# A change to a kernel

A Trainium2 kernel in raw Bass. Each change is traced through the code before it is run; then its result is given, and at the end why.

## The inputs

From the reference program:

~~~python
kernel_name = 'mk_gnn_preln_d2_gnn_r32_72d554'
~~~

The reference program's inputs, by name, type and shape:

~~~text
x: float32 [3125, 256]
src: int32 [53125]
dst: int32 [53125]
edge_attr_64: float32 [53125, 64]
L0_gnn_W1: float32 [64, 256]
L0_gnn_b1: float32 [256]
L0_gnn_W2: float32 [256, 256]
L0_gnn_b2: float32 [256]
L0_gnn_U1: float32 [512, 256]
L0_gnn_c1: float32 [256]
L0_gnn_U2: float32 [256, 256]
L0_gnn_c2: float32 [256]
L1_gnn_W_in: float32 [256, 256]
L1_gnn_b_in: float32 [256]
L1_gnn_W_out: float32 [256, 256]
L1_gnn_b_out: float32 [256]
~~~

## The kernel

This version passes the check below. Parts that the changes do not touch are left out, as marked.

~~~python
import concourse.bass as bass
from concourse import mybir
from contextlib import ExitStack
FP32 = mybir.dt.float32
FP16 = mybir.dt.float16
BF16 = mybir.dt.bfloat16
I32 = mybir.dt.int32
U32 = mybir.dt.uint32
ALU = mybir.AluOpType
ACT = mybir.ActivationFunctionType
AX = mybir.AxisListType
N_NODES = 3125
N_EDGES = 53125
D = 256
R = 64
P = 125
NT = N_NODES // P
EC = N_EDGES // P
NSTEPS = 6
# ... lines 20 to 27 left out
NW = TG * GW
CHK = 114
SLOT = 25
NCH = EC // SLOT
Q = 25
NPATCH = N_NODES // Q
PPB = P // Q
PW = 4
KEYS = NT * Q
MAGIC = 1.5 * 2.0 ** 23
# ... lines 38 to 43 stand in the diff
        self.eng, self.sem, self.n = eng, sem, 0
    def __call__(self, ins):
        self.n += 1
        ins.then_inc(self.sem, 1)
        self.eng.wait_ge(self.sem, self.n)
def prepare(nc, t, x, src, dst, h_dram):
    with ExitStack() as ctx:
        sb = lambda n, s, d: ctx.enter_context(nc.sbuf_tensor(n, s, d))
        sem = lambda n: ctx.enter_context(nc.semaphore(n))
# ... lines 53 to 59 left out
        after = sb("after", [CHK, (N_EDGES - 1) // CHK], I32)
# ... lines 61 to 63 left out
        bucket_h = sb("bucket_h", [P, EC], FP16)
        hot = sb("hot", [P, NT, EC], FP16)
        pick = sb("pick", [P, 2 * NT - 1], FP16)
# ... lines 67 to 71 left out
        made, chain, var_ready, std_ready, norm_ready, h_ready, h_out = (
            sem(n) for n in ("made", "prep_chain", "var_ready", "std_ready", "norm_ready", "h_ready", "h_out"))
        ids_in, next_in, hot_made, histogram, falls_ready, groups_ready, ends_set, passed_ready, rows_set = (
            sem(n) for n in ("ids_in", "next_in", "hot_made", "histogram", "falls_ready", "groups_ready", "ends_set",
                             "passed_ready", "rows_set"))
        XC = 5
        x_in = [sem(f"x_in{c}") for c in range(NT // XC)]
        block = ctx.enter_context(nc.Block())
        @block.sync
        def _(sp):
            sp.dma_start(t.dst_i[:, :], dst.rearrange("(p c) -> p c", p=P)).then_inc(ids_in, 16)
            sp.dma_start(here[:, :], dst[0:N_EDGES - 1].rearrange("(p c) -> p c", p=CHK)).then_inc(next_in, 16)
            sp.dma_start(after[:, :], dst[1:N_EDGES].rearrange("(p c) -> p c", p=CHK)).then_inc(next_in, 16)
            x_v = x.rearrange("(n p) d -> p n d", p=P)
            for c in range(NT // XC):
                sp.dma_start(xs[:, c * XC:(c + 1) * XC, :], x_v[:, c * XC:(c + 1) * XC, :]).then_inc(x_in[c], 16)
            h_v = h_dram.rearrange("(n p) d -> p n d", p=P)
            for c in range(NT // XC):
                sp.wait_ge(h_ready, c + 1)
                sp.dma_start(h_v[:, c * XC:(c + 1) * XC, :], hs[:, c * XC:(c + 1) * XC, :]).then_inc(h_out, 16)
            sp.wait_ge(h_out, 16 * (NT // XC))
# ... lines 93 to 111 left out
        def _(pe):
            pe.wait_ge(made, 10)
            for b in range(NT):
                pe.wait_ge(hot_made, b + 2)
                last = nc.tensor.matmul(ps_hot[0:NT, 0:EC], pick[:, NT - 1 - b:2 * NT - 1 - b], hot[:, b, :],
                                        start=(b == 0), stop=(b == NT - 1))
            last.then_inc(histogram, 1)
            pe.wait_ge(falls_ready, 1)
            nc.tensor.matmul(ps[:, 8:9], t.ones[0:CHK, :], falls[:, :], start=True, stop=True)
            pe.wait_ge(groups_ready, 1)
            nc.tensor.matmul(ps[:, 0:1], t.before[0:NT, :], groups, start=True, stop=True).then_inc(ends_set, 1)
            pe.wait_ge(passed_ready, 1)
            nc.tensor.matmul(ps_row[:, 0:2 * NG], t.ones[0:NT - 1, :], passed[0:NT - 1, :, :].rearrange("p a g -> p (a g)"),
                             start=True, stop=True).then_inc(rows_set, 1)
        @block.scalar
        def _(act):
            act.wait_ge(var_ready, 1)
            nc.scalar.activation(rstd[:, :], nmr[:, :], ACT.Sqrt).then_inc(std_ready, 1)
            act.wait_ge(norm_ready, 1)
            for n in range(NT):
                last = nc.scalar.activation(hs[:, n, :], xs[:, n, :], ACT.Relu, bias=nmr[:, n:n + 1],
                                            scale=rstd[:, n:n + 1])
                if n % XC == XC - 1:
                    last.then_inc(h_ready, 1)
        @block.vector
        def _(dve):
            link = Link(dve, chain)
# ... lines 139 to 145 left out
            link(v.tensor_scalar(bucket[:, :], t.dst_f[:, :], -float(P // 2), 1.0 / P, ALU.add, ALU.mult))
# ... lines 147 to 164 left out
            v.scalar_tensor_tensor(out=nmr[:, :], in0=mv[:, :, 0], scalar=-1.0, in1=rstd[:, :],
                                   op0=ALU.mult, op1=ALU.mult).then_inc(norm_ready, 1)
# ... lines 167 to 170 left out
            v.tensor_scalar(groups, groups, MAGIC, None, ALU.subtract).then_inc(groups_ready, 1)
# ... lines 172 to 175 left out
            v.tensor_scalar(passed[:, 1, :], t.cols[0:NT, 0:NG], end, spare, ALU.is_ge, ALU.mult).then_inc(passed_ready, 1)
# ... lines 177 to 186 left out
def edge_sort(nc, t, src, attr, in_order):
    with ExitStack() as ctx:
        sb = lambda n, s, d: ctx.enter_context(nc.sbuf_tensor(n, s, d))
        sem = lambda n: ctx.enter_context(nc.semaphore(n))
# ... lines 191 to 205 left out
        ids_in, chain, filled, passed, counted, totals = (
            sem("s_" + n) for n in ("ids_in", "chain", "filled", "passed", "counted", "totals"))
        attr_in = [sem("attr_in0"), sem("attr_in1")]
        scattered = [sem("scattered0"), sem("scattered1")]
# ... lines 210 to 212 left out
        block = ctx.enter_context(nc.Block())
        @block.sync
        def _(sp):
            def load(c, q, turn):
                if turn is not None:
                    sp.wait_ge(scattered[q], turn * SENT)
                sp.dma_start(attrs[:, q, :, :], attr_v[:, c, :, :]).then_inc(attr_in[q], 16)
            with sp.If(sp.value_load(t.unsorted[0:1, 0:1], min_val=0, max_val=N_EDGES) > 0):
                sp.dma_start(src_i[:, :], src.rearrange("(p c) -> p c", p=P)).then_inc(ids_in, 16)
                load(0, 0, None)
                load(1, 1, None)
                with sp.Fori(1, HALVES) as k:
                    load(2 * k, 0, k)
                    load(2 * k + 1, 1, k)
                load(NCH - 1, 0, HALVES)
        @block.gpsimd
        def _(pool):
            pool.memset(t.gate_cell[:, :], 0.0).then_inc(passed, 1)
            def scatter(q, turn):
# ... lines 232 to 234 left out
                for s in range(SLOT):
                    at = slot_pos[:, q, s:s + 1].bitcast(U32)
# ... lines 237 to 248 left out
        def _(pe):
            with pe.If(pe.value_load(t.unsorted[0:1, 0:1], min_val=0, max_val=N_EDGES) > 0):
                pe.wait_ge(counted, 1)
                nc.tensor.matmul(ps[:, 0:NPATCH], t.before[0:P, :], cnt[:, :], start=True, stop=True)
                nc.tensor.matmul(ps[:, 128:128 + NPATCH], t.ones[0:P, :], cnt[:, :], start=True, stop=True).then_inc(totals, 1)
        @block.vector
        def _(dve):
# ... lines 256 to 263 left out
            with dve.If(dve.value_load(t.unsorted[0:1, 0:1], min_val=0, max_val=N_EDGES) > 0):
# ... lines 265 to 277 left out
                dve.sem_inc(counted, 1)
# ... lines 279 to 284 left out
                with dve.Fori(0, NPATCH) as b:
# ... lines 286 to 289 left out
                    v.tensor_tensor(hot[:, :], hot[:, :], rank[:, :], ALU.mult).then_inc(chain, 1)
# ... lines 291 to 306 left out
def need(eng, sem, value):
    if not isinstance(value, int) or value > 0:
        eng.wait_ge(sem, value)
# ... lines 310 to 322 left out
def split_row(nc, link, t, parts, row, work):
    v = nc.vector
    hi, rest = work[:, 0, :], work[:, 1, :]
    acc = work[:, 2, :]
# ... lines 327 to 332 left out
    link(v.scalar_tensor_tensor(out=acc, in0=hi, scalar=t.ident[0:3, 1:2], in1=acc, op0=ALU.mult, op1=ALU.add))
    link(v.tensor_tensor(rest, rest, hi, ALU.subtract))
    link(v.scalar_tensor_tensor(out=acc, in0=rest, scalar=t.ident[0:3, 2:3], in1=acc, op0=ALU.mult, op1=ALU.add))
    link(v.tensor_copy(parts[:, :], acc))
def edge_messages(nc, t, x, h_dram, src, dst, attr, in_order, W1, b1, W2, b2):
    with ExitStack() as ctx:
        sb = lambda n, s, d: ctx.enter_context(nc.sbuf_tensor(n, s, d))
        pb = lambda n, s: ctx.enter_context(nc.psum_tensor(n, s, FP32))
        sem = lambda n: ctx.enter_context(nc.semaphore(n))
# ... lines 342 to 347 left out
        at = sb("attr_tile", [128, 2, NW, R], FP32)
# ... lines 349 to 366 left out
        (w_in, b_split, chain, turned, copied, up_done, sig_ready, hid_ready, gate_done,
         gate_ready, msg_ready, high_ready, low_ready, ids_ready, hot_ready, sum_done, sum_added, passed) = (sem("m_" + n) for n in names)
        rec_in = [sem("rec_in0"), sem("rec_in1")]
        ids_chain, w1_clear, xh_in = sem("ids_chain"), sem("w1_clear"), sem("xh_in")
        hg_in = [sem("hg_in0"), sem("hg_in1")]
        DEPTH = 4
        LOADS = 3 * TG * 16
        block = ctx.enter_context(nc.Block())
# ... lines 375 to 421 left out
        def _(pe):
            pe.wait_ge(w_in, 7 * 16)
            pe.wait_ge(b_split, 1)
            def step(back):
# ... lines 426 to 453 left out
                if g is not None:
                    pe.wait_ge(high_ready, g.n + 1)
                    pe.wait_ge(low_ready, g.n + 1)
# ... lines 457 to 466 left out
        def _(act):
            act.wait_ge(w_in, 7 * 16)
            def step(back):
                g = back(3)
                if g is not None:
                    act.wait_ge(msg_ready, g.n + 1)
                    need(act, sum_done, (g.n - 1) * TG)
                    nc.scalar.mul(msg_hi[:, g.slot, :, 0:D], msg[:, :, :], MSG_SCALE).then_inc(high_ready, 1)
# ... lines 475 to 497 left out
        def _(dve):
# ... lines 499 to 505 left out
            dve.sem_inc(b_split, 1)
            def step(back):
                g = back(0)
                if g is not None:
# ... lines 510 to 514 left out
                    v.tensor_tensor(local, ids[:, g.slot, 1, :, :], of_group(t.bucket_node), ALU.subtract).then_inc(ids_chain, 1)
# ... lines 516 to 519 left out
                    v.scalar_tensor_tensor(out=local, in0=skip[:, g.slot, :, :], scalar=-float(4 * N_NODES), in1=local,
                                           op0=ALU.mult, op1=ALU.add).then_inc(ids_ready, 1)
# ... lines 522 to 530 left out
                if g is not None:
                    dve.wait_ge(high_ready, g.n + 1)
                    v.scalar_tensor_tensor(out=msg_lo[:, g.slot, :, :], in0=msg[:, :, :], scalar=MSG_SCALE,
                                           in1=msg_hi[:, g.slot, :, 0:D], op0=ALU.mult, op1=ALU.subtract).then_inc(low_ready, 1)
                g = back(2)
                if g is not None:
# ... lines 537 to 540 left out
                    v.tensor_tensor(msg[:, :, :], gate[:, :, :], hg[:, g.slot, :, :], ALU.mult).then_inc(msg_ready, 1)
# ... lines 542 to 556 left out
def node_update(nc, t, x1_dram, src, dst, in_order, U1, c1, U2, c2):
    with ExitStack() as ctx:
        sb = lambda n, s, d: ctx.enter_context(nc.sbuf_tensor(n, s, d))
        pb = lambda n, s: ctx.enter_context(nc.psum_tensor(n, s, FP32))
        sem = lambda n: ctx.enter_context(nc.semaphore(n))
# ... lines 562 to 576 left out
        (w_in, b_split, chain, sums_set, turned, copied, up_done, sig_ready, hid_ready,
         down_done, base_ready, x1_ready, stats_ready) = (sem("u_" + n) for n in names)
        stored = sem("x1_stored")
        DEPTH = 2
        block = ctx.enter_context(nc.Block())
        @block.sync
        def _(sp):
            sp.dma_start(u1[:, :, :], U1.rearrange("(m p) n -> p m n", p=128)).then_inc(w_in, 16)
            sp.dma_start(u2[:, :, :], U2.rearrange("(m p) n -> p m n", p=128)).then_inc(w_in, 16)
            sp.dma_start(c1c[:, :], c1.rearrange("(m p) -> p m", p=128), allow_slow_non_contiguous=True).then_inc(w_in, 16)
            for r in range(3):
                sp.dma_start(c2r[r:r + 1, :], c2.rearrange("(o n) -> o n", o=1)).then_inc(w_in, 16)
            load_patches(sp, t, (0, SHARE[0]), src, dst, in_order, t.patches_in)
            sp.wait_ge(x1_ready, NT)
            sp.dma_start(x1_dram.rearrange("(n p) d -> p n d", p=P), t.x1[:, :, :]).then_inc(stored, 16)
            sp.wait_ge(stored, 16)
        @block.gpsimd
        def _(pool):
            def step(back):
                g = back(0)
                if g is not None:
                    need(pool, turned, g.n - 1)
                    pool.tensor_copy(cat[:, g.slot, 0, :], t.h[:, bass.ds(g.n, 1), :].rearrange("p o d -> p (o d)")).then_inc(sums_set, 1)
                    pool.tensor_copy(cat[:, g.slot, 1, :], t.sums[:, bass.ds(g.n, 1), 0:D].rearrange("p o d -> p (o d)")).then_inc(sums_set, 1)
            pipeline(pool, NT, DEPTH, step)
# ... lines 602 to 650 left out
        def _(dve):
# ... lines 652 to 655 left out
            dve.sem_inc(b_split, 1)
# ... lines 657 to 682 left out
def node_input(nc, t, y_dram, src, dst, in_order, Win, bin_):
    with ExitStack() as ctx:
        sb = lambda n, s, d: ctx.enter_context(nc.sbuf_tensor(n, s, d))
        pb = lambda n, s: ctx.enter_context(nc.psum_tensor(n, s, FP32))
        sem = lambda n: ctx.enter_context(nc.semaphore(n))
# ... lines 688 to 704 left out
        (w_in, b_split, chain, var_ready, std_ready, norm_ready, h_ready, turned_, copied, in_done,
         sig_ready, y_ready, chunk_done, max_ready, max_all, stored) = (sem("i_" + n) for n in names)
        DEPTH = 1
        block = ctx.enter_context(nc.Block())
        @block.sync
        def _(sp):
            sp.dma_start(wi[:, :, :], Win.rearrange("(m p) n -> p m n", p=128)).then_inc(w_in, 16)
            for r in range(3):
                sp.dma_start(bir[r:r + 1, :], bin_.rearrange("(o n) -> o n", o=1)).then_inc(w_in, 16)
            load_patches(sp, t, (SHARE[0], SHARE[1]), src, dst, in_order, t.patches_in)
        @block.gpsimd
        def _(pool):
            pool.memset(big[:, :], 0.0).then_inc(max_all, 1)
            load_patches(pool, t, (SHARE[1], SHARE[2]), src, dst, in_order, t.patches_in_too)
            pool.wait_ge(max_ready, 1)
            pool.partition_all_reduce(big[:, 1:2], big[:, 0:1], 128, bass.bass_isa.ReduceOp.max).then_inc(max_all, 1)
            pool.wait_ge(max_all, 2)
        @block.tensor
        def _(pe):
            def step(back):
                g = back(0)
                if g is not None:
                    pe.wait_ge(h_ready, g.n + 1)
                    need(pe, copied, g.n)
                    turn_chunk(nc, psT, h2[:, g.slot, :, :], t.ident).then_inc(turned_, 1)
                g = back(1)
                if g is not None:
                    if isinstance(g.n, int) and g.n == 0:
                        pe.wait_ge(w_in, 4 * 16)
                        pe.wait_ge(b_split, 1)
                    pe.wait_ge(copied, g.n + 1)
                    need(pe, y_ready, g.n)
                    multiply_chunk(nc, psY, hT[:, g.slot, :], wi, t.ones_h, bip).then_inc(in_done, 1)
            pipeline(pe, NCHUNK, DEPTH, step)
        @block.scalar
        def _(act):
# ... lines 741 to 743 left out
            def step(back):
                g = back(0)
                if g is not None:
                    need(act, turned_, g.n - 1)
                    for n in range(CH):
                        at = bass.ds(g.n * CH + n, 1)
                        last = nc.scalar.activation(h2[:, g.slot, n, :], t.x1[:, at, :].rearrange("p o d -> p (o d)"), ACT.Relu,
                                                    bias=nmr[:, at], scale=rstd[:, at])
# ... lines 752 to 760 left out
                if g is not None:
                    act.wait_ge(y_ready, g.n + 1)
                    act.dma_start(y_v[:, bass.ds(g.n * CH, CH), :], y[:, bass.ds(g.n * CH, CH), :]).then_inc(stored, 16)
            y_v = y_dram.rearrange("(n p) d -> p n d", p=P)
            pipeline(act, NCHUNK, DEPTH + 1, step)
            act.wait_ge(stored, 16 * NCHUNK)
        @block.vector
        def _(dve):
            link = Link(dve, chain)
# ... lines 770 to 776 left out
            v.scalar_tensor_tensor(out=nmr[:, :], in0=mv[:, :, 0], scalar=-1.0, in1=rstd[:, :],
                                   op0=ALU.mult, op1=ALU.mult).then_inc(norm_ready, 1)
            dve.wait_ge(w_in, 4 * 16)
            split_row(nc, link, t, bip, bir, biw)
            dve.sem_inc(b_split, 1)
            def step(back):
# ... lines 783 to 790 left out
                if g is not None:
                    dve.wait_ge(sig_ready, g.n + 1)
                    of_chunk = y[:, bass.ds(g.n * CH, CH), :]
                    for (of, gate), (_, to) in zip(products(psY, sg[:, :, :]), products(psY, of_chunk)):
                        last = v.tensor_tensor(to, of, gate, ALU.mult)
# ... lines 796 to 798 left out
            pipeline(dve, NCHUNK, DEPTH, step)
            dve.wait_ge(chunk_done, NCHUNK)
# ... lines 801 to 806 left out
            link(v.tensor_scalar(t.scale[:, 0:1].bitcast(I32), bits(2), -1.0, float((254 + 13) << 23), ALU.mult, ALU.add))
            link(v.tensor_scalar(t.scale[:, 1:2].bitcast(I32), bits(2), float(13 << 23), None, ALU.subtract))
def load_patches(eng, t, patches, src, dst, in_order, loaded):
    def load(src, dst):
        with eng.Fori(*patches) as n:
            row = eng.value_load(t.patch_row[0:1, bass.ds(n, 1)], min_val=0, max_val=N_EDGES - PW * WIN)
            for k, a in enumerate((src, dst)):
                eng.dma_start(t.patch_ids[:, k, bass.ds(n * PW, PW)],
                              a[bass.ds(row, PW * WIN)].rearrange("(p j) -> p j", j=PW)).then_inc(loaded, 16)
    with eng.If(eng.value_load(t.unsorted[0:1, 0:1], min_val=0, max_val=N_EDGES) > 0):
        load(in_order[0], in_order[1])
# ... lines 818 to 824 stand in the diff
        NE = NPATCH * PW
        source = sb("source", [128, NE], FP32)
        first_i = sb("first_i", [128, NPATCH, PW], I32)
# ... lines 828 to 834 stand in the diff
        KH = (NT + 1) // 2
        ps = [ctx.enter_context(nc.psum_tensor(f"ps_count{i}", [128, 2, 512], FP32)) for i in range(2)]
        chain, made, part_ready, key_ready, window_done, taken = (
# ... lines 838 to 849 stand in the diff
                g = back(0)
                if g is None:
                    return
                pe.wait_ge(part_ready, g.n + 1)
                need(pe, taken, g.n - 1)
                for j in range(PW):
                    pe.wait_ge(key_ready, g.n * PW + j + 1)
                    for h in range(2):
                        k0, k1 = tiles(h)
                        last = nc.tensor.matmul(ps[g.slot][:, h, 0:(k1 - k0) * Q], hot_part[:, g.slot, j, :],
                                                hot_key[:, g.slot, j, k0 * Q:k1 * Q], start=(j == 0), stop=(j == PW - 1))
                last.then_inc(window_done, 1)
            pipeline(pe, NPATCH, 0, step)
        @block.scalar
        def _(act):
            def take(b, c, slot):
                act.wait_ge(window_done, b * PPB + (c + 1))
                bucket = t.counts[0:P, bass.ds(b * N_NODES, N_NODES)].rearrange("p (k j) -> p k j", k=NT)
                for h in range(2):
                    k0, k1 = tiles(h)
                    last = nc.scalar.copy(bucket[:, k0:k1, c * Q:(c + 1) * Q],
                                          ps[slot][0:P, h, 0:(k1 - k0) * Q].rearrange("p (k j) -> p k j", j=Q))
                last.then_inc(taken, 1)
            with act.Fori(0, NT // 2) as pair:
                for n in range(2 * PPB):
                    take(pair * 2 + n // PPB, n % PPB, n % 2)
            for n in range((NT // 2) * 2 * PPB, NPATCH):
                take(n // PPB, n % PPB, n % 2)
        @block.vector
        def _(dve):
            link = Link(dve, chain)
# ... lines 881 to 884 left out
            link(v.tensor_copy(source[:, :], t.patch_ids[:, 0, :]))
            link(v.tensor_scalar(key[:, :], source[:, :], -float(P // 2), 1.0 / P, ALU.add, ALU.mult))
            link(v.tensor_scalar(key[:, :], key[:, :], MAGIC, None, ALU.add))
            link(v.tensor_scalar(key[:, :], key[:, :], MAGIC, None, ALU.subtract))
            link(v.scalar_tensor_tensor(out=part[:, :], in0=key[:, :], scalar=-float(P), in1=source[:, :],
                                        op0=ALU.mult, op1=ALU.add))
            dve.wait_ge(made, 3)
            link(v.tensor_tensor(local[:, :], t.patch_ids[:, 1, :], flat(first_i[:, :, :]), ALU.subtract))
            link(v.tensor_scalar(ok[:, :], local[:, :], 0.0, None, ALU.is_ge))
            link(v.scalar_tensor_tensor(out=ok[:, :], in0=local[:, :], scalar=float(Q), in1=ok[:, :],
                                        op0=ALU.is_lt, op1=ALU.mult))
            link(v.scalar_tensor_tensor(out=key[:, :], in0=key[:, :], scalar=float(Q), in1=local[:, :],
                                        op0=ALU.mult, op1=ALU.add))
            link(v.scalar_tensor_tensor(out=key[:, :], in0=key[:, :], scalar=1.0, in1=ok[:, :], op0=ALU.add, op1=ALU.mult))
            link(v.tensor_scalar(key[:, :], key[:, :], 1.0, None, ALU.subtract))
# ... lines 900 to 912 left out
def degrees(nc, t):
    with ExitStack() as ctx:
        sb = lambda n, s, d: ctx.enter_context(nc.sbuf_tensor(n, s, d))
        sem = lambda n: ctx.enter_context(nc.semaphore(n))
# ... lines 917 to 926 left out
        chain, place_made, split_ready, summed = (sem("d_" + n) for n in ("chain", "place_made", "split_ready", "summed"))
        block = ctx.enter_context(nc.Block())
        @block.gpsimd
        def _(pool):
            pool.iota(place_i[:, :], pattern=[[-Q, PPB]], base=0, channel_multiplier=1).then_inc(place_made, 1)
        @block.tensor
        def _(pe):
            pe.wait_ge(split_ready, 1)
            nc.tensor.matmul(ps[:, 0:NPATCH], t.ones[0:P, :], split[:, :, :].rearrange("p b q -> p (b q)"),
                             start=True, stop=True).then_inc(summed, 1)
        @block.vector
        def _(dve):
            link = Link(dve, chain)
            v = nc.vector
            link(v.tensor_scalar(deg[:, :], t.sums[:, :, D], 1.0 / MSG_SCALE, None, ALU.mult))
# ... lines 942 to 944 left out
            link(v.scalar_tensor_tensor(out=in_patch[:, :], in0=place[:, :], scalar=float(Q), in1=in_patch[:, :],
                                        op0=ALU.is_lt, op1=ALU.mult))
            v.tensor_tensor(split[:, :, :], deg[:, :].rearrange("p (b o) -> p b o", o=1).to_broadcast([P, NT, PPB]),
                            in_patch[:, :].rearrange("p (o q) -> p o q", o=1).to_broadcast([P, NT, PPB]), ALU.mult).then_inc(split_ready, 1)
            link(v.tensor_scalar(inv[:, :], deg[:, :], 1.0, None, ALU.max))
            for i in range(NSTEPS):
                link(v.tensor_scalar(t.inv_deg[:, 1, i, :], inv[:, :], float(i + 1), None, ALU.mult))
                link(v.reciprocal(t.inv_deg[:, 0, i, :], t.inv_deg[:, 1, i, :]))
                link(v.tensor_scalar(t.inv_deg[:, 1, i, :], t.inv_deg[:, 0, i, :], 1.0 / LOW, None, ALU.mult))
            dve.wait_ge(summed, 1)
            link(v.tensor_copy(edges[:, :], ps[:, 0:NPATCH]))
            link(v.tensor_tensor_scan(start[:, :], t.ones[:, 0:NPATCH], edges[:, :], 0.0, ALU.mult, ALU.add))
            link(v.tensor_tensor(start[:, :], start[:, :], edges[:, :], ALU.subtract))
# ... lines 958 to 978 stand in the diff
        one = lambda a: a.rearrange("p (o d) -> p o d", o=1)
        block = ctx.enter_context(nc.Block())
        def steps(eng, do):
            for c in range(2):
                for i in range(NSTEPS):
                    at = (c * NSTEPS + i) * NT
                    for n in range(SL):
                        do(c, i, Turn(0, n, SL), at)
                    with eng.Fori(1, NT // SL) as k:
                        for n in range(SL):
# ... lines 989 to 1001 stand in the diff
                for odd in range(2):
                    for n in range(NT):
                        m = odd * NT + n
                        if m >= SL:
                            pe.wait_ge(val_ready, r * (2 * NT) + (m - SL + 1))
                        for k in range(NT):
                            if n == 0 and (k == 0 or k > NT - SL):
                                pe.wait_ge(term_ready, r * (2 * NT) + (m + max(k, NT - SL) + 1))
                            last = nc.tensor.matmul(ps[m % SL][:, 0:2 * HALF],
                                                    t.counts[0:P, n * N_NODES + k * P:n * N_NODES + k * P + 128],
                                                    term[odd][:, k, :], start=(k == 0), stop=(k == NT - 1))
                        last.then_inc(product, 1)
        @block.scalar
        def _(act):
            def do(c, i, g, at):
                n = g.n + at
                q = g.slot
                act.wait_ge(product, n + 1)
                need(act, val_ready, n - SL + 1)
                nc.scalar.activation(low[:, q, :], ps[q][0:P, HALF:2 * HALF], ACT.Copy,
                                     scale=t.inv_deg[:, 1, i, bass.ds(g.n, 1)]).then_inc(low_ready, 1)
                if i < NSTEPS - 1:
                    made = term[(i + 1) % 2]
                    act.wait_ge(val_ready, n + 1)
                    nc.scalar.copy(made[:, bass.ds(g.n, 1), 0:HALF], one(val[:, q, :])).then_inc(high_ready, 1)
                    act.wait_ge(rest_ready, n - c * NT + 1)
                    nc.scalar.mul(made[:, bass.ds(g.n, 1), HALF:2 * HALF], one(rest[:, q, :]), LOW).then_inc(term_ready, 1)
# ... lines 1029 to 1050 stand in the diff
                if not isinstance(n, int) or n >= SL:
                    dve.wait_ge(acc_ready, n - SL + 1)
                v.scalar_tensor_tensor(out=val[:, q, :], in0=ps[q][0:P, 0:HALF], scalar=t.inv_deg[:, 0, i, bass.ds(g.n, 1)],
                                       in1=low[:, q, :], op0=ALU.mult, op1=ALU.add).then_inc(val_ready, 1)
                if i < NSTEPS - 1:
                    dve.wait_ge(high_ready, n - c * NT + 1)
                    v.tensor_tensor(rest[:, q, :], val[:, q, :], term[(i + 1) % 2][:, bass.ds(g.n, 1), 0:HALF].rearrange("p o d -> p (o d)"),
                                    ALU.subtract).then_inc(rest_ready, 1)
                else:
# ... lines 1060 to 1065 stand in the diff
    with ExitStack() as ctx:
        sb = lambda n, s, d: ctx.enter_context(nc.sbuf_tensor(n, s, d))
        sem = lambda n: ctx.enter_context(nc.semaphore(n))
        acc = sb("acc_all", [P, NT, D], FP32)
        total = sb("total", [P, NT, D], FP32)
        rows = sb("rows", [128, 2, GW, D], FP32)
        idx = sb("row_idx", [128, 2, GW], I32)
        hot = sb("hot_row", [128, 2, GW, P], FP32)
        ps = [ctx.enter_context(nc.psum_tensor(f"ps_gather{i}", [128, 512], FP32)) for i in range(2)]
        names = ["chain", "acc_in", "ids_ready", "hot_ready", "product", "added", "term_ready", "stored", "passed", "scaled", "out_done"]
        chain, acc_in, ids_ready, hot_ready, product, added, term_ready, stored, passed, scaled, out_done = (sem("e_" + n) for n in names)
        rows_in = [sem("rows_in0"), sem("rows_in1")]
        tiled = lambda a: a.rearrange("(n p) d -> p n d", p=P)
        block = ctx.enter_context(nc.Block())
        crowded = lambda eng: eng.If(eng.value_load(t.crowded[0:1, 0:1], min_val=0, max_val=1) > 0)
        @block.sync
        def _(sp):
            with crowded(sp):
                sp.dma_start(acc[:, :, :], tiled(y_dram)).then_inc(acc_in, 16)
                for i in range(NSTEPS):
                    sp.wait_ge(term_ready, i + 1)
                    sp.dma_start(tiled(term_dram), total[:, :, :]).then_inc(stored, 16)
                sp.wait_ge(scaled, 1)
                sp.dma_start(tiled(d_dram), acc[:, :, :]).then_inc(out_done, 16)
                sp.wait_ge(stored, 16 * NSTEPS)
                sp.wait_ge(out_done, 16)
        @block.gpsimd
        def _(pool):
            with crowded(pool):
                pool.memset(t.gate_cell[:, :], 0.0).then_inc(passed, 1)
                for i in range(NSTEPS):
                    def step(back):
# ... lines 1098 to 1101 left out
                        need(pool, product, n - 1)
                        pool.wait_ge(ids_ready, n + 1)
                        if i > 0 and isinstance(g.n, int):
                            pool.wait_ge(stored, 16 * i)
                        pool.wait_ge(passed, n + 1)
                        pool.tensor_tensor(t.gate_cell[:, 1:2], t.gate_cell[:, 0:1], t.gate_cell[:, 0:1], ALU.add).then_inc(passed, 1)
                        for j in range(GW):
                            pool.indirect_dma_start(
                                out=rows[:, g.slot, j, :], out_offset=None, in_=(term_dram if i else y_dram)[:, :],
# ... lines 1111 to 1115 left out
        def _(pe):
            with crowded(pe):
                for i in range(NSTEPS):
                    def step(back):
# ... lines 1120 to 1125 left out
                        need(pe, added, n - 1 + (i + 1) if not isinstance(n, int) or n > 1 else 0)
# ... lines 1127 to 1129 left out
                        last.then_inc(product, 1)
                    pipeline(pe, NG, 0, step)
        @block.vector
        def _(dve):
            v = nc.vector
            with crowded(dve):
                for i in range(NSTEPS):
                    if i > 0:
                        dve.wait_ge(stored, 16 * i)
                    v.memset(total[:, :, :], 0.0).then_inc(added, 1)
                    def step(back):
                        g = back(0)
                        if g is not None:
# ... lines 1143 to 1145 left out
                            need(dve, product, n - 1)
# ... lines 1147 to 1150 left out
                        if g is not None:
                            n = g.n + i * NG
                            b = dve.value_load(t.group_bucket_i[0:1, bass.ds(g.n, 1)], min_val=0, max_val=NT - 1)
                            dve.wait_ge(product, n + 1)
# ... lines 1155 to 1159 left out
                    v.tensor_tensor(total[:, :, :], total[:, :, :],
                                    t.inv_deg[:, 0, i, :].rearrange("p (n o) -> p n o", o=1).to_broadcast([P, NT, D]),
                                    ALU.mult).then_inc(term_ready, 1)
                    dve.wait_ge(term_ready, i + 1)
                    if i == 0:
                        dve.wait_ge(acc_in, 16)
                    else:
                        dve.wait_ge(chain, i)
# ... lines 1168 to 1175 stand in the diff
                                   src[:, u // 2, (u % 2) * 128:(u % 2 + 1) * 128], ident[0:P, 0:P])
    return last
def turned(psT, out):
    full = 2 * CH // 4
    return [(psT[:, 0:full, 0:4 * P], out[:, 0:full * 4 * P].rearrange("p (b c) -> p b c", b=full)),
            (psT[:, full, 0:(2 * CH - 4 * full) * P], out[:, full * 4 * P:2 * CH * P])]
def multiply_chunk(nc, psO, xT, w, ones, bias_parts):
    for n in range(CH):
# ... lines 1184 to 1189 left out
def products(psO, tiles):
    even = CH // 2
    return [(psO[0:P, 0:even, :].rearrange("p b (h d) -> p (b h) d", h=2), tiles[:, 0:2 * even, :]),
            (psO[0:P, even:even + 1, 0:D], tiles[:, 2 * even:CH, :])]
def node_output(nc, t, x1_dram, d_dram, Wout, bout, out):
    with ExitStack() as ctx:
        sb = lambda n, s, d: ctx.enter_context(nc.sbuf_tensor(n, s, d))
        pb = lambda n, s: ctx.enter_context(nc.psum_tensor(n, s, FP32))
        sem = lambda n: ctx.enter_context(nc.semaphore(n))
# ... lines 1199 to 1202 left out
        acc = sb("acc_out", [P, NCHUNK, CH, D], FP32)
        x1 = sb("x1_out", [P, NCHUNK, CH, D], FP32)
        dT = sb("dT", [128, 2, 2 * CH * P], FP32)
# ... lines 1206 to 1208 left out
        w_in, b_split, chain, turned_, copied, out_done, res_ready = (sem("o_" + n) for n in names)
        acc_in = [sem(f"acc_in{c}") for c in range(NCHUNK)]
        x1_in = [sem(f"x1_in{c}") for c in range(NCHUNK)]
        stored = sem("out_stored")
        block = ctx.enter_context(nc.Block())
        rows = lambda a, c: a.rearrange("(c n p) d -> c p n d", n=CH, p=P)[c]
        @block.sync
        def _(sp):
            for c in range(NCHUNK):
                sp.dma_start(acc[:, c, :, :], rows(d_dram, c)).then_inc(acc_in[c], 16)
                if c == 0:
                    sp.dma_start(wo[:, :, :], Wout.rearrange("(m p) n -> p m n", p=128)).then_inc(w_in, 16)
                sp.dma_start(x1[:, c, :, :], rows(x1_dram, c)).then_inc(x1_in[c], 16)
            for c in range(NCHUNK):
                sp.wait_ge(res_ready, c + 1)
                sp.dma_start(rows(out, c), x1[:, c, :, :]).then_inc(stored, 16)
            sp.wait_ge(stored, 16 * NCHUNK)
        @block.tensor
        def _(pe):
            for c in range(NCHUNK + 1):
                if c < NCHUNK:
                    pe.wait_ge(acc_in[c], 16)
                    if c > 0:
                        pe.wait_ge(copied, c)
                    turn_chunk(nc, psT, acc[:, c, :, :], t.ident).then_inc(turned_, 1)
                if c > 0:
                    if c == 1:
                        pe.wait_ge(w_in, 4 * 16)
                        pe.wait_ge(b_split, 1)
                    pe.wait_ge(copied, c)
                    if c > 1:
                        pe.wait_ge(res_ready, c - 1)
                    multiply_chunk(nc, psO, dT[:, (c - 1) % 2, :], wo, t.ones_h, bop).then_inc(out_done, 1)
        @block.scalar
        def _(act):
            for r in range(3):
                act.dma_start(bor[r:r + 1, :], bout.rearrange("(o n) -> o n", o=1)).then_inc(w_in, 16)
            for c in range(NCHUNK):
                act.wait_ge(turned_, c + 1)
                if c > 1:
                    act.wait_ge(out_done, c - 1)
                for of, to in turned(psT, dT[:, c % 2, :]):
                    last = nc.scalar.activation(to, of, ACT.Copy, scale=t.scale[:, 1:2])
                last.then_inc(copied, 1)
        @block.vector
        def _(dve):
            link = Link(dve, chain)
            dve.wait_ge(w_in, 4 * 16)
            split_row(nc, link, t, bop, bor, bow)
            dve.sem_inc(b_split, 1)
            for c in range(NCHUNK):
                dve.wait_ge(out_done, c + 1)
                dve.wait_ge(x1_in[c], 16)
                for of, to in products(psO, x1[:, c, :, :]):
                    last = nc.vector.tensor_tensor(to, to, of, ALU.add)
                last.then_inc(res_ready, 1)
class Tables:
    pass
def gnn_kernel(nc, x, src, dst, attr, W1, b1, W2, b2, U1, c1, U2, c2, Win, bin_, Wout, bout, out):
    dram = lambda n, s: nc.dram_tensor(n, s, FP32).ap()
    h_dram = dram("h_nodes", [N_NODES, D])
    in_order = (nc.dram_tensor("src_in_order", [N_EDGES], I32).ap(), nc.dram_tensor("dst_in_order", [N_EDGES], I32).ap(),
# ... lines 1271 to 1276 stand in the diff
    with ExitStack() as ctx:
        keep = lambda scope: (lambda n, s, d: scope.enter_context(nc.sbuf_tensor(n, s, d)))
        sb = keep(ctx)
        t.ident = sb("ident", [128, 128], FP32)
        t.ones_h = sb("ones_h", [128, 128], BF16)
        t.gate_cell = sb("gate_cell", [1, 2], FP32)
# ... lines 1283 to 1285 left out
        t.scale = sb("scale", [128, 2], FP32)
        t.inv_deg = sb("inv_deg", [P, 2, NSTEPS, NT], FP32)
# ... lines 1288 to 1294 left out
        with ExitStack() as nodes:
            sb = keep(nodes)
            t.before = sb("before", [128, 128], FP32)
# ... lines 1298 to 1311 left out
            t.sums = nodes.enter_context(nc.sbuf_tensor("sums", [P, NT, D + 1], FP32))
            t.x1 = nodes.enter_context(nc.sbuf_tensor("x1", [P, NT, D], FP32))
            t.h = nodes.enter_context(nc.sbuf_tensor("h", [P, NT, D], FP32))
            edge_messages(nc, t, x, h_dram, src, dst, attr, in_order, W1, b1, W2, b2)
            t.moments = nodes.enter_context(nc.sbuf_tensor("moments", [P, NT, 6], FP32))
            degrees(nc, t)
            node_update(nc, t, x1_dram, src, dst, in_order, U1, c1, U2, c2)
# ... lines 1319 to 1326 stand in the diff
        "L0_gnn_U2", "L0_gnn_c2", "L1_gnn_W_in", "L1_gnn_b_in", "L1_gnn_W_out", "L1_gnn_b_out"]
def kernel(**inputs):
    import numpy as _np
    import concourse.bacc as _bacc
    from concourse import mybir as _mybir
    from concourse.bass_utils import run_bass_kernel_spmd as _run
    nc = _bacc.Bacc("TRN2", target_bir_lowering=False, num_devices=1)
    arrays, args = {}, []
    for name in _INS:
# ... lines 1336 to 1340 left out
        args.append(nc.dram_tensor(f"in_{name}", a.shape, _mybir.dt.from_np(a.dtype), kind="ExternalInput").ap())
    args.append(nc.dram_tensor("out_0", (N_NODES, D), FP32, kind="ExternalOutput").ap())
# ... lines 1343 to 1345 left out
~~~

## The check

Each version is built for the chip and then run in the instruction-level simulator with its race detector on. The run must end, and the outputs must be finite and agree with the reference within bounds. A version can fail by a data race, a semaphore race, a deadlock, NaN or inf, wrong values, a read of memory that it has not written, or a refusal by the build. The simulator fills memory that was never written with NaN and refuses most reads of bytes that still belong to an earlier tile.

## Change 1, to the kernel above

~~~diff
--- before.py
+++ after.py
@@ -38,6 +38,8 @@
 HALF = D // 2
 MSG_SCALE = 1024.0
 COLS = 256
+CH = 5
+NCHUNK = NT // CH
 LOW = 2048.0
 class Link:
     def __init__(self, eng, sem):
@@ -818,7 +820,7 @@
     with eng.Else():
         load(src, dst)
 SHARE = (52, 87, NPATCH)
-def count_edges(nc, t):
+def count_edges(nc, t, y_dram, scaled_dram, pair_dram):
     with ExitStack() as ctx:
         sb = lambda n, s, d: ctx.enter_context(nc.sbuf_tensor(n, s, d))
         sem = lambda n: ctx.enter_context(nc.semaphore(n))
@@ -828,7 +830,10 @@
         local = sb("local", [128, NE], FP32)
         key = sb("key", [128, NE], FP32)
         part = sb("part", [128, NE], FP32)
-        ok = sb("ok", [128, NE], FP32)
+        ok = source
+        ys = sb("ys", [P, CH, HALF], FP32)
+        ys_rest = sb("ys_rest", [P, CH, HALF], FP32)
+        ys_pair = sb("ys_pair", [P, CH, 2 * HALF], FP16)
         cols_h = sb("cols_h", [128, KEYS], FP16)
         hot_part = sb("hot_part", [128, 2, PW, 128], FP16)
         hot_key = sb("hot_key", [128, 2, PW, KEYS], FP16)
@@ -838,12 +843,44 @@
             sem("c_" + n) for n in ("chain", "made", "part_ready", "key_ready", "window_done", "taken"))
         block = ctx.enter_context(nc.Block())
         tiles = lambda h: (0, KH) if h == 0 else (KH, NT)
+        ys_in, ys_scaled, ys_high, ys_left, ys_low, ys_out, pair_out = (
+            sem("c_" + n) for n in ("ys_in", "ys_scaled", "ys_high", "ys_left", "ys_low", "ys_out", "pair_out"))
+        by_half = lambda a: a.rearrange("(n p) (c d) -> c p n d", p=P, c=2)
+        parts = [(c, slice(k * CH, (k + 1) * CH)) for c in range(2) for k in range(NCHUNK)]
+        @block.sync
+        def _(sp):
+            for i, (c, n) in enumerate(parts):
+                if i > 0:
+                    sp.wait_ge(ys_left, i)
+                    sp.wait_ge(ys_out, 16 * i)
+                sp.dma_start(ys[:, :, :], by_half(y_dram)[c][:, n, :]).then_inc(ys_in, 16)
+                sp.wait_ge(ys_scaled, i + 1)
+                sp.dma_start(by_half(scaled_dram)[c][:, n, :], ys[:, :, :]).then_inc(ys_out, 16)
+                if c == 1:
+                    sp.wait_ge(ys_low, i + 1)
+                    sp.dma_start(pair_dram.rearrange("(n p) d -> p n d", p=P)[:, n, :], ys_pair[:, :, :]).then_inc(pair_out, 16)
+            sp.wait_ge(ys_out, 16 * len(parts))
+            sp.wait_ge(pair_out, 16 * NCHUNK)
         @block.gpsimd
         def _(pool):
             pool.iota(first_i[:, :, :], pattern=[[Q, NPATCH], [0, PW]], base=0, channel_multiplier=0).then_inc(made, 1)
             pool.iota(cols_h[:, :], pattern=[[1, KEYS]], base=0, channel_multiplier=0,
                       allow_small_or_imprecise_dtypes=True).then_inc(made, 1)
             pool.memset(t.counts[:, NT * N_NODES:NT * N_NODES + 8], 0.0).then_inc(made, 1)
+            for i, (c, n) in enumerate(parts):
+                pair = t.term[0][:, n, :] if c == 0 else ys_pair[:, :, :]
+                pool.wait_ge(ys_in, 16 * (i + 1))
+                pool.tensor_scalar(ys[:, :, :], ys[:, :, :], t.scale[0:P, 0:1], None, ALU.mult).then_inc(ys_scaled, 1)
+                pool.wait_ge(ys_scaled, i + 1)
+                if i > NCHUNK:
+                    pool.wait_ge(pair_out, 16 * (i - NCHUNK))
+                pool.tensor_copy(pair[:, :, 0:HALF], ys[:, :, :]).then_inc(ys_high, 1)
+                pool.wait_ge(ys_high, i + 1)
+                if i > 0:
+                    pool.wait_ge(ys_low, i)
+                pool.tensor_tensor(ys_rest[:, :, :], ys[:, :, :], pair[:, :, 0:HALF], ALU.subtract).then_inc(ys_left, 1)
+                pool.wait_ge(ys_left, i + 1)
+                pool.tensor_scalar(pair[:, :, HALF:2 * HALF], ys_rest[:, :, :], LOW, None, ALU.mult).then_inc(ys_low, 1)
         @block.tensor
         def _(pe):
             def step(back):
@@ -958,21 +995,21 @@
             link(v.tensor_scalar(t.patch_row[:, :], start[:, :], float(N_EDGES - PW * WIN), None, ALU.min))
             link(v.tensor_reduce(most[:, :], edges[:, :], AX.X, ALU.max))
             link(v.tensor_scalar(t.crowded[:, :], most[:, :], float(PW * WIN), None, ALU.is_gt))
-def diffusion(nc, t, y_dram, d_dram):
+def diffusion(nc, t, scaled_dram, pair_dram, d_dram):
     with ExitStack() as ctx:
         sb = lambda n, s, d: ctx.enter_context(nc.sbuf_tensor(n, s, d))
         sem = lambda n: ctx.enter_context(nc.semaphore(n))
-        term = [sb(f"term{i}", [P, NT, 2 * HALF], FP16) for i in range(2)]
+        term = t.term
         acc = sb("acc", [P, NT, HALF], FP32)
         SL = 5
         low = sb("low_sum", [P, SL, HALF], FP32)
         rest = low
         val = sb("val", [P, SL, HALF], FP32)
         ps = [ctx.enter_context(nc.psum_tensor(f"ps_term{i}", [128, 512], FP32)) for i in range(SL)]
-        names = ["chain", "y_in", "product", "low_ready", "val_ready", "high_ready", "rest_ready", "term_ready", "acc_ready", "stored"]
-        chain, y_in, product, low_ready, val_ready, high_ready, rest_ready, term_ready, acc_ready, stored = (
+        names = ["pair_in", "y_in", "product", "low_ready", "val_ready", "high_ready", "rest_ready", "term_ready", "acc_ready", "stored"]
+        pair_in, y_in, product, low_ready, val_ready, high_ready, rest_ready, term_ready, acc_ready, stored = (
             sem("f_" + n) for n in names)
-        y_v = y_dram.rearrange("(n p) (c d) -> c p n d", p=P, c=2)
+        y_v = scaled_dram.rearrange("(n p) (c d) -> c p n d", p=P, c=2)
         d_v = d_dram.rearrange("(n p) (c d) -> c p n d", p=P, c=2)
         PER = NT * NSTEPS
         PAIRS = NSTEPS // 2
@@ -989,13 +1026,17 @@
                             do(c, i, Turn(k, n, SL), at)
         @block.sync
         def _(sp):
+            sp.dma_start(acc[:, :, :], y_v[0]).then_inc(y_in, 16)
+            sp.wait_ge(product, PER - NT)
+            sp.dma_start(term[0][:, :, :], pair_dram.rearrange("(n p) d -> p n d", p=P)).then_inc(pair_in, 16)
             for c in range(2):
-                if c:
-                    sp.wait_ge(stored, 16)
-                sp.dma_start(acc[:, :, :], y_v[c]).then_inc(y_in, 16)
-                sp.wait_ge(acc_ready, (c + 1) * PER)
-                sp.dma_start(d_v[c], acc[:, :, :]).then_inc(stored, 16)
-            sp.wait_ge(stored, 32)
+                for k in range(NCHUNK):
+                    n = slice(k * CH, (k + 1) * CH)
+                    sp.wait_ge(acc_ready, (c + 1) * PER - NT + (k + 1) * CH)
+                    sp.dma_start(d_v[c][:, n, :], acc[:, n, :]).then_inc(stored, 16)
+                    sp.wait_ge(stored, 16 * (c * NCHUNK + k + 1))
+                    if c == 0:
+                        sp.dma_start(acc[:, n, :], y_v[1][:, n, :]).then_inc(y_in, 16)
         @block.tensor
         def _(pe):
             with pe.Fori(0, 2 * PAIRS) as r:
@@ -1029,22 +1070,11 @@
             steps(act, do)
         @block.vector
         def _(dve):
-            link = Link(dve, chain)
             v = nc.vector
-            def split_y(c):
-                dve.wait_ge(y_in, 16 * (c + 1))
-                if c:
-                    dve.wait_ge(product, PER)
-                    dve.wait_ge(term_ready, PER)
-                link(v.tensor_scalar(acc[:, :, :], acc[:, :, :], t.scale[0:P, 0:1], None, ALU.mult))
-                link(v.tensor_copy(term[0][:, :, 0:HALF], acc[:, :, :]))
-                link(v.tensor_tensor(term[1][:, :, :].bitcast(FP32), acc[:, :, :], term[0][:, :, 0:HALF], ALU.subtract))
-                v.tensor_scalar(term[0][:, :, HALF:2 * HALF], term[1][:, :, :].bitcast(FP32), LOW, None,
-                                ALU.mult).then_inc(term_ready, NT)
-                dve.wait_ge(term_ready, c * PER + NT)
+            dve.sem_inc(term_ready, NT)
             def do(c, i, g, at):
                 if i == 0 and isinstance(g.n, int) and g.n == 0:
-                    split_y(c)
+                    dve.wait_ge(y_in, 16 * (1 + c * NCHUNK))
                 n = g.n + at
                 q = g.slot
                 dve.wait_ge(low_ready, n + 1)
@@ -1060,6 +1090,10 @@
                     dve.wait_ge(val_ready, n + 1)
                 a = acc[:, bass.ds(g.n, 1), :]
                 v.tensor_tensor(a, a, one(val[:, q, :]), ALU.add).then_inc(acc_ready, 1)
+                if c == 0 and i == NSTEPS - 1 and isinstance(g.n, int) and g.n == SL - 1:
+                    dve.wait_ge(pair_in, 16)
+                    dve.wait_ge(term_ready, PER)
+                    dve.sem_inc(term_ready, NT)
             steps(dve, do)
             dve.wait_ge(acc_ready, 2 * PER)
 def gathered_diffusion(nc, t, y_dram, term_dram, d_dram):
@@ -1168,8 +1202,6 @@
                     v.tensor_tensor(acc[:, :, :], acc[:, :, :], total[:, :, :], ALU.add).then_inc(chain, 1)
                     dve.wait_ge(chain, i + 1)
                 v.tensor_scalar(acc[:, :, :], acc[:, :, :], t.scale[0:P, 0:1], None, ALU.mult).then_inc(scaled, 1)
-CH = 5
-NCHUNK = NT // CH
 def turn_chunk(nc, psT, src, ident):
     for u in range(2 * CH):
         last = nc.tensor.transpose(psT[:, u // 4, (u % 4) * P:(u % 4 + 1) * P],
@@ -1271,6 +1303,8 @@
                 dram("attr_in_order", [N_EDGES, R]))
     x1_dram = dram("x1_nodes", [N_NODES, D])
     y_dram = dram("y_nodes", [N_NODES, D])
+    scaled_dram = dram("y_scaled", [N_NODES, D])
+    pair_dram = nc.dram_tensor("y_pairs", [N_NODES, D], FP16).ap()
     d_dram = dram("diffused", [N_NODES, D])
     term_dram = dram("gathered_term", [N_NODES, D])
     t = Tables()
@@ -1319,8 +1353,10 @@
             node_input(nc, t, y_dram, src, dst, in_order, Win, bin_)
         with ExitStack() as graph:
             t.counts = graph.enter_context(nc.sbuf_tensor("counts", [128, NT * N_NODES + 8], FP16))
-            count_edges(nc, t)
-            diffusion(nc, t, y_dram, d_dram)
+            t.term = [graph.enter_context(nc.sbuf_tensor("term0", [P, NT, 2 * HALF], FP16))]
+            count_edges(nc, t, y_dram, scaled_dram, pair_dram)
+            t.term.append(graph.enter_context(nc.sbuf_tensor("term1", [P, NT, 2 * HALF], FP16)))
+            diffusion(nc, t, scaled_dram, pair_dram, d_dram)
         gathered_diffusion(nc, t, y_dram, term_dram, d_dram)
         node_output(nc, t, x1_dram, d_dram, Wout, bout, out)
 _INS = ["x", "src", "dst", "edge_attr_64", "L0_gnn_W1", "L0_gnn_b1", "L0_gnn_W2", "L0_gnn_b2", "L0_gnn_U1", "L0_gnn_c1",
~~~

### Trace

1. The diff, hunk by hunk.
   - Constants: `CH = 5` and `NCHUNK = 5` move to the top.
   - `count_edges`: signature grows; `ok = source`; new `ys`, `ys_rest`, `ys_pair`; seven semaphores; a new sync body; pool work over ten `parts`, writing `t.term[0]` for c = 0 and `ys_pair` for c = 1.
   - `diffusion`, setup and sync: `term = t.term`; `pair_in` replaces `chain`; `y_v` comes from `scaled_dram`. `term[0]` is reloaded after `product` 125; `acc` is stored and reloaded in five chunks.
   - `diffusion`, vector: `split_y` goes. A bare `sem_inc(term_ready, NT)` stands at the start, and another inside c = 0, i = 5, g.n = 4.
   - `gnn_kernel`: two DRAM tensors; term0 is allocated before `count_edges`, term1 after.

2. Does `ok = source` destroy a value still needed? The last printed read of `source` is `in1=source[:, :]` in the linked op that makes `part`. The first write of `ok` comes after it, behind a `Link` wait. Lines 900 to 912 are left out. On the printed lines this closes.

3. SBUF in `count_edges`, per partition. counts is 78133*2 = 156266 and term0 is 25*256*2 = 12800. Five int/float [128, 500] tensors take 10000. The three ys buffers take 7680, cols_h 1250, hot_part 2048 and hot_key 10000. The sum is 200044. The printed persistent tensors (ident 512, ones_h 256, gate_cell 8, scale 8, inv_deg 1200) bring it to 202028. The Trainium skill (SBUF) gives about 208 KiB usable, which is 212992, so about 10.7 KiB is left for the persistent tables in left-out lines. `patch_ids` at 4 bytes would take 4000 of it. The total cannot be closed, but nothing printed exceeds the limit.

4. The staging loop, i = 0. SP loads `ys` (`ys_in` 16), pool scales (`ys_scaled` 1), and SP stores while pool copies the high half (`ys_high` 1), makes `ys_rest` (`ys_left` 1) and writes the low half (`ys_low` 1). At i = 1 SP waits `ys_left` 1 and `ys_out` 16 before overwriting `ys`. Both readers are then done, since `ys_left` follows the wait on `ys_high`. `ys_rest` is rewritten only after `ys_low` i.
   At i = 5 `ys_pair` gets its first write, and SP waits `ys_low` 6 before storing it. At i = 6 pool waits `pair_out` 16. At i = 9 it waits `pair_out` 64, and SP ends with `ys_out` 160 and `pair_out` 80. Only one DMA per semaphore is in flight. Every pool dependency has its own wait, and pool touches SBUF only. This closes, with no cycle.

5. Who writes the operands? `y_dram` is complete after `act.wait_ge(stored, 16 * NCHUNK)` in the earlier block. `t.scale` comes from `node_input`. All 25 tiles of `t.term[0]` are written by parts 0 to 4. The first `dve.sem_inc(term_ready, NT)` therefore publishes data finished in an earlier block.

6. Is the reload of `term[0]` safe? Tiles are numbered 0 to 149 for c = 0, 25 per step. Step i reads `term[i % 2]`, so `term[0]` is last read in step 4, tiles 100 to 124. SP waits `product` 125. ACT last writes `term[0]` at i = 3, counted in `term_ready` 125, which step 4 awaited (r = 2, k = 24: 100 + 25). DVE's read for `rest` precedes that increment through `rest_ready`. The reload is ordered.

7. The `acc` chunks. For c = 0, k = 0 SP waits `acc_ready` 130, which covers tiles 125 to 129. It stores, waits `stored` 16 and reloads. DVE waits `y_in` 96 = 16*6 before the first op of c = 1, a full total of all six loads. For c = 1 the last wait is 300 = 2*PER. This closes.

8. The second `sem_inc`. ACT contributes 5*25 and the start 25, so `term_ready` reaches 150. DVE waits for 150 and `pair_in` 16, then makes it 175. PE's waits in r = 2 stop at 150, and those of r = 3 start at 171. No wait can be met by the wrong increment. SP's DMA depends only on `product` 125, so DVE's wait has no cycle.

9. What else did PE's wait on `term_ready` protect? PE writes `ps[m % SL]`, and its reuse guard is `if m >= SL: pe.wait_ge(val_ready, ...)`. For m = 0 to 4 of each r there is no `val_ready` wait.
   Inside c = 0, at r = 1, m = 0, k = 0, PE waits `term_ready` 71 = 25 + 46. ACT's 46th increment comes after `val_ready` 46, so tile 45 in slot 0 has been read. By k = 24 the wait is 75, which covers all five slots. The term wait thus doubled as the bank guard.

10. The same place at r = 3, m = 0, which is tile 150 in `ps[0]`. Its previous content is tile 145 (145 % 5 = 0). PE's last `val_ready` wait, at r = 2, m = 49, is 100 + 45 = 145, which covers tiles 0 to 144 only. Next come waits on `term_ready` 171 and 172 to 175. DVE raised it to 175 right after tile 129 (i = 5, g.n = 4), long before tile 145.
    Before the change the increment came from `split_y(1)`, issued after DVE's loop over c = 0 and behind `dve.wait_ge(product, PER)`. Its linked chain followed DVE's tile 149.

11. Is there another edge? Tile 145 is read by ACT (`low`, from `ps[q]` columns 128 to 255) after `product` 146, and by DVE (`val`) after `low_ready` 146. PE waits on nothing raised by those reads before `start=True` of tile 150 overwrites columns 0 to 255 of that bank. Tiles 151 to 154 stand the same way against 146 to 149; the first `val_ready` wait in r = 3 is 151, at m = 5. PE's own program order says nothing about ACT or DVE. The hunk for old lines 989 to 1001 shows the PE body's opening in full, so no wait is hidden there. The Trainium skill (PSUM) states that TensorE writing one bank and quadrant while ScalarE or VectorE reads it is a collision that the hardware does not arbitrate.

12. Weighing. Staging, the reload and the `acc` chunks are ordered; space is unproved but plausible. The certain fault is the missing order between the reads of PSUM tiles 145 to 149 and the matmuls of tiles 150 to 154, caused by raising `term_ready` early at g.n = 4. The reads may win in time on some schedules, but nothing orders them, and the race detector looks for exactly that. The forecast is a data race on the `ps_term` banks at the change of halves.

Verdict before the run: it fails with a data race (chance of passing: 8 in 100).

### Result

The version failed with a data race.

~~~text
PsumBankConflict: PSUM bank conflict (core 0): PE WRITE(ps_term0) and the earlier DVE READ(ps_term0) both use PSUM bank 0, partitions 0-31, and nothing orders them: the earlier instruction is DVE instruction #3143 and engine PE is only synchronized with DVE instructions through #3141.
Prior Instruction I-9459 : DVE TensorScalarPtr out=[dt.float32@val_set:[[640, 125], [1, 128]]] in=[dt.float32@ps_term0_set:[[512, 125], [1, 128]], dt.float32@inv_deg_set:R[DVE_tmp_9464][[300, 125], [1, 1]], dt.float32@low_sum_set:[[640, 125], [1, 128]]] op0=AluOpType.mult reverse0=False op1=AluOpType.add reverse1=False apply_transpose=False is_tensor_scalar_addr=False is_scalar_tensor_tensor=True is_tensor_tensor_scan=False negate_second_output=False  update:S[f_val_ready]++1
Current Instruction I-5015 :  PE Matmult wait:S[f_term_ready]>=R[PE_tmp_5012] out=[dt.float32@ps_term0_set:[[512, 128], [1, 256]]] in=[dt.float16@term0_set:[[6400, 125], [1, 256]], dt.float16@counts_set:[[78133, 125], [1, 128]]] start_tensor_calc=True stop_tensor_calc=False tile_size=(128, 128) tile_position=(0, 0) 
~~~

## Trying a fix

Steps 9 to 11 found this: the PE write to `ps_term0`, behind `f_term_ready`, is tile 150; DVE read #3143, raising `f_val_ready`, fits tile 145, beyond #3141. The early `sem_inc(term_ready, NT)` must become one increment per tile, each following that tile's `val_ready` wait.

~~~diff
--- before.py
+++ after.py
@@ -1091,8 +1091,10 @@
                 a = acc[:, bass.ds(g.n, 1), :]
                 v.tensor_tensor(a, a, one(val[:, q, :]), ALU.add).then_inc(acc_ready, 1)
-                if c == 0 and i == NSTEPS - 1 and isinstance(g.n, int) and g.n == SL - 1:
-                    dve.wait_ge(pair_in, 16)
-                    dve.wait_ge(term_ready, PER)
-                    dve.sem_inc(term_ready, NT)
+                if c == 0 and i == NSTEPS - 1:
+                    if isinstance(g.n, int) and g.n == 0:
+                        dve.wait_ge(term_ready, PER)
+                    if isinstance(g.n, int) and g.n == SL - 1:
+                        dve.wait_ge(pair_in, 16)
+                    dve.sem_inc(term_ready, 1)
             steps(dve, do)
             dve.wait_ge(acc_ready, 2 * PER)
~~~

DVE raises `term_ready` from 150 to 175 over tiles 125 to 149. PE's wait for 171 then follows the reads of tile 145, and 175 follows tile 149, before tiles 151 to 154. `pair_in` still precedes 171, and the total stays 175. The new risk is an increment mixing with ACT's 125, but tile 125 already follows PE's wait for 150. A later fault hidden by this one remains the larger doubt. Chance of passing: 85 in 100.

The patched version passed the check.

In the passing run the simulator's race detector reported no race; the patched version was not run on a chip. The patch cures the fault. PE can no longer finish tile 150 before the reads of tile 149, though its own bank needs only those of tile 145. The cause's "must become one increment per tile" is false: the whole `sem_inc(term_ready, NT)` placed after tile 149's `val_ready` wait would also order the banks.

## Why change 1 failed

The deciding rule comes from the Trainium skill (PSUM) and the checker's message: a PE write and a DVE read of one bank and quadrant must be ordered. The skill says the hardware does not arbitrate: overlap raises an error and corrupts reads. A chip is exposed whenever the two overlap (not run). Before change 1 the increment stood behind `y_in` 32, which SP's load raised only after `acc_ready` 150.

The trace in hindsight. The forecast was right, and by the real cause. Steps 9 to 11 decided it, and they hold: the last `val_ready` wait is 2*50 + 45 = 145, while PE's first term wait of r = 3 is 3*50 + 21 = 171. Step 2 rested on left-out lines 900 to 912, and step 3 on unprinted tables; the patched version keeps both the alias and the allocations, which settles space and the alias for the check. The staging loop, the `term[0]` reload and the `acc` chunks of steps 4 to 7 also stand unchanged in the patched version.

To carry over. When a data-ready increment moves earlier, list what else its waiters relied on it for. Here `term_ready` also held PE off PSUM slots at the first SL tiles of each turn, where no `val_ready` wait stands.
